# A change to a kernel

A Trainium2 kernel in Tile. Each change is traced through the code before it is run; then its result is given, and at the end why.

## The inputs

From the reference program:

~~~python
kernel_name = 'mk_gnn_preln_d1_gnn_r8_e6f850'
def setup_inputs(seed: int=0):
    np.random.seed(seed)
    _w = jnp.asarray
    def _rec_inputs():
        import jax
        import jax.numpy as jnp
        _gk = jax.random.key(seed)
        x = -0.000202 + 1 * jax.random.normal(jax.random.fold_in(_gk, 1), (12500, 128), jnp.float32)
        _s = jax.random.randint(jax.random.fold_in(_gk, 2), (200000,), 0, 12500, jnp.int32)
        _d = jax.random.randint(jax.random.fold_in(_gk, 3), (200000,), 0, 12500, jnp.int32)
        _loop = jnp.arange(12500, dtype=jnp.int32)
        src = jnp.concatenate([_s, _d, _loop])
        dst = jnp.concatenate([_d, _s, _loop])
        _o = jnp.argsort(dst, stable=True)
        src = src[_o]
        dst = dst[_o]
        edge_attr_20 = -8.62073e-06 + 0.999901 * jax.random.normal(jax.random.fold_in(_gk, 12), (412500, 20), jnp.float32)
        edge_weight = jax.random.uniform(jax.random.fold_in(_gk, 13), (412500,), jnp.float32, 0.0, 0.999999)
        return (x, src, dst, edge_attr_20, edge_weight)
    x, src, dst, edge_attr_20, edge_weight = _rec_inputs()
    def _L0_gnn_setup():
        import jax, jax.numpy as jnp
        import numpy as np
        N_ATOMS = 6250
        N_EDGES = 200000
        N_ATOM_BASIS = 128
        N_RBF = 20
        N_FILTERS = 128
        LOG2 = 0.6931471805599453
        def ssp(x):
            return jax.nn.softplus(x) - LOG2
        key = jax.random.key(seed)
        ks = jax.random.split(key, 16)
        x = jax.random.normal(ks[0], (N_ATOMS, N_ATOM_BASIS), dtype=jnp.float32)
        f_ij = jax.random.normal(ks[1], (N_EDGES, N_RBF), dtype=jnp.float32)
        rcut_ij = jax.random.uniform(ks[2], (N_EDGES,), dtype=jnp.float32)
        idx_i = jnp.sort(jax.random.randint(ks[3], (N_EDGES,), 0, N_ATOMS))
        idx_j = jax.random.randint(ks[4], (N_EDGES,), 0, N_ATOMS)
        s = lambda fi: 1.0 / np.sqrt(fi)
        W_in2f = jax.random.normal(ks[5], (N_ATOM_BASIS, N_FILTERS), dtype=jnp.float32) * s(N_ATOM_BASIS)
        W_f1 = jax.random.normal(ks[6], (N_RBF, N_FILTERS), dtype=jnp.float32) * s(N_RBF)
        b_f1 = jnp.zeros((N_FILTERS,), dtype=jnp.float32)
        W_f2 = jax.random.normal(ks[7], (N_FILTERS, N_FILTERS), dtype=jnp.float32) * s(N_FILTERS)
        b_f2 = jnp.zeros((N_FILTERS,), dtype=jnp.float32)
        W_o1 = jax.random.normal(ks[8], (N_FILTERS, N_ATOM_BASIS), dtype=jnp.float32) * s(N_FILTERS)
        b_o1 = jnp.zeros((N_ATOM_BASIS,), dtype=jnp.float32)
        W_o2 = jax.random.normal(ks[9], (N_ATOM_BASIS, N_ATOM_BASIS), dtype=jnp.float32) * s(N_ATOM_BASIS)
        b_o2 = jnp.zeros((N_ATOM_BASIS,), dtype=jnp.float32)
        return {'x': x, 'f_ij': f_ij, 'rcut_ij': rcut_ij, 'idx_i': idx_i, 'idx_j': idx_j, 'W_in2f': W_in2f, 'W_f1': W_f1, 'b_f1': b_f1, 'W_f2': W_f2, 'b_f2': b_f2, 'W_o1': W_o1, 'b_o1': b_o1, 'W_o2': W_o2, 'b_o2': b_o2}
    _L0_gnn_all = _L0_gnn_setup()
    _L0_gnn_in = {k: v for k, v in _L0_gnn_all.items() if k in ('W_in2f', 'W_f1', 'b_f1', 'W_f2', 'b_f2', 'W_o1', 'b_o1', 'W_o2', 'b_o2')}
    del _L0_gnn_all
    return {'x': x, 'src': src, 'dst': dst, 'edge_attr_20': edge_attr_20, 'edge_weight': edge_weight, 'L0_gnn_W_in2f': _L0_gnn_in['W_in2f'], 'L0_gnn_W_f1': _L0_gnn_in['W_f1'], 'L0_gnn_b_f1': _L0_gnn_in['b_f1'], 'L0_gnn_W_f2': _L0_gnn_in['W_f2'], 'L0_gnn_b_f2': _L0_gnn_in['b_f2'], 'L0_gnn_W_o1': _L0_gnn_in['W_o1'], 'L0_gnn_b_o1': _L0_gnn_in['b_o1'], 'L0_gnn_W_o2': _L0_gnn_in['W_o2'], 'L0_gnn_b_o2': _L0_gnn_in['b_o2']}
~~~

## The kernel

This version passes the check below. Parts that the changes do not touch are left out, as marked.

~~~python
import math
from contextlib import ExitStack
import concourse.bass as bass
import concourse.tile as tile
from concourse import mybir
from concourse.ap import dram_disjoint_views
from concourse.masks import make_identity
from concourse._compat import with_exitstack
F32 = mybir.dt.float32
BF16 = mybir.dt.bfloat16
F16 = mybir.dt.float16
I32 = mybir.dt.int32
AF = mybir.ActivationFunctionType
ALU = mybir.AluOpType
PSUM = bass.MemoryType.PSUM
P = 128
TG = 16
CH = 512
NCHUNK = TG * P // CH
QT = CH // P
SEGS = (59,39,30,27,19,14,8,8)
RW = P + 1
# ... lines 23 to 27 left out
UT = 7
# ... lines 29 to 33 left out
HQ = 7
PV = 120
WIN = PV * QT
SORTED = (6, 11, 16, 21, 25, 30, 35, 39, 43, 47, 51, 55, 60, 64, 69, 73, 78, 82, 87, 91, 96, 101, 105, 110, 115, 119, 124, 130, 135, 140, 145, 150)
# ... lines 38 to 42 left out
def sequence(n_edges):
    permuted = SORTED
    n = NPG + ceil_div(n_edges - NPG * NCHUNK * WIN, NCHUNK * CH)
    off, size = [], []
# ... lines 47 to 80 left out
):
    nc = tc.nc
    N, D = x.shape
    NGA, _, RBF, _ = f_t.shape
    permuted, NG, off, size = sequence(n_edges)
# ... lines 86 to 89 left out
    SUMT = ceil_div(N + P, P)
    parts = next(n for n in range(3, SUMT + 1) if SUMT % n == 0)
# ... lines 92 to 98 left out
    class Segment:
# ... lines 100 to 143 left out
        def read(self, b):
# ... lines 145 to 151 left out
    QN = QT * P
    NQ = ceil_div(N, QN)
    NC = NG * NCHUNK
    NPART = ceil_div(NC, P)
# ... lines 156 to 175 left out
    after = sbuf("after", [P, P], F16)
    rest_of = sbuf("rest_of", [P, P], F16)
    turn = sbuf("turn", [P, NCHUNK, QT])
    places = sbuf("places", [P, P])
# ... lines 180 to 191 left out
    segs = [Segment(k) for k in range(len(SEGS))]
# ... lines 193 to 199 left out
    ln = ctx.enter_context(tc.tile_pool(name="ln", bufs=2))
# ... lines 201 to 257 left out
    def ranges(psum):
        ends = ln.tile([P, 2, NPART], F32, name="ends", bufs=1)
# ... lines 260 to 269 left out
        nc.vector.tensor_reduce(worst, ends, axis=mybir.AxisListType.XY, op=ALU.max)
        nbad = psum.tile([P, QT, P], F32, name="nbad", tag="acc")[:1, 0, :1]
        nc.tensor.matmul(nbad, worst, ones, start=True, stop=True)
        nc.vector.tensor_copy(bad[:, NFLAG - 3:NFLAG - 2], nbad)
    def constants():
        early[0] = load_x(0)
# ... lines 276 to 289 left out
        nc.gpsimd.iota(places, pattern=[[1, P]], base=0, channel_multiplier=0,
                       allow_small_or_imprecise_dtypes=True)
# ... lines 292 to 306 left out
        nc.vector.scalar_tensor_tensor(after, ident, BIG, after, op0=ALU.mult, op1=ALU.add)
# ... lines 308 to 310 left out
    def permute_constants():
# ... lines 312 to 330 left out
        at = ln.tile([P, 1], F32, name="row_at", bufs=1)
# ... lines 332 to 337 left out
        ind = ln.tile([P, 5], F32, name="ind", bufs=1)
        nc.vector.tensor_scalar(ind, places[:, RBF:RBF + 5], at, None, op0=ALU.is_equal)
        for T in sels:
            edge_t = T * P
            half_t = edge_t / 2
            for t, (e0, e1, c) in enumerate(((1.0, 0.0, -edge_t), (0.5, 0.5, -half_t - 1.0),
# ... lines 344 to 347 left out
                w = ln.tile([P, 2], F32, name="sel_w", bufs=1)
# ... lines 349 to 359 left out
    def late_biases(psum):
        nc.vector.tensor_scalar(nbo1, bo1, -1.0, None, op0=ALU.mult)
        b12 = psum.tile([P, QT, P], F32, name="b12_out", tag="acc")[:, 0, :]
        nc.tensor.matmul(b12, bo1.to_broadcast([P, P]), wo2, start=True, stop=True)
        nc.vector.tensor_add(bo2, b12, bo2)
    early = {}
    quads = []
    def make_h(q, psum, halves=False):
        n = min(QT, NTILE - q * QT)
        xb = early.pop(q, None)
        if xb is None:
            xb = load_x(q)
            for _ in range(6 if halves else 3):
                yield
        st = ln.tile([P, QT, 6], F32, name="st")
        mv = ln.tile([P, QT, 2], F32, name="mv")
# ... lines 376 to 378 left out
        if halves:
            yield
        rs = ln.tile([P, QT], F32, name="rs")
# ... lines 382 to 384 left out
        ve = ln.tile([P, QT], F32, name="ve")
        nc.vector.tensor_scalar(ve[:, :n], mv[:, :n, 1], EPS, -0.5, op0=ALU.add, op1=ALU.mult)
        r2 = ln.tile([P, QT], F32, name="r2")
# ... lines 388 to 395 left out
        if halves:
            yield
        xps = psum.tile([P, QT, P], F32, name="xps", tag="acc")
        for i in range(n):
            nc.tensor.transpose(xps[:, i, :], xb[:, i, :], ident)
        if halves:
            yield
        xT = ln.tile([P, QT, P], F32, name="xT")
        nc.scalar.activation(xT[:, :n, :], xps[:, :n, :], AF.Relu)
        yield
        hps = psum.tile([P, QT, P], F32, name="hps", tag="acc")
        for i in range(n):
            nc.tensor.matmul(hps[:, i, :], xT[:, i, :], win, start=True, stop=True)
        if halves:
            yield
        left = ln.tile([P, QT, P], F32, name="left")
        nc.scalar.activation(left[:, :n, :], hps[:, :n, :], AF.Copy)
        hb = ln.tile([P, QT, 3, P], BF16, name="hb")
        nc.scalar.activation(hb[:, :n, 0, :], left[:, :n, :], AF.Copy)
        yield
        nc.vector.tensor_sub(left[:, :n, :], left[:, :n, :], hb[:, :n, 0, :])
        if halves:
            yield
        nc.scalar.activation(hb[:, :n, 1, :], left[:, :n, :], AF.Copy)
        yield
        nc.vector.tensor_sub(hb[:, :n, 2, :], left[:, :n, :], hb[:, :n, 1, :])
        for (b, rows), table in zip(tables, h3_t):
# ... lines 423 to 431 left out
            if q == NQ - 1:
# ... lines 433 to 449 left out
    def x_pieces(t0, n):
# ... lines 451 to 454 left out
        if full:
            pieces.append((P, slice(0, full), slice(n0, n0 + full * P)))
        if rest:
            pieces.append((rest, slice(full, n), slice(n0 + full * P, N)))
# ... lines 459 to 466 left out
    def finish(t0, n, sT, quad, psum, z, xo=None, bank=("v", 3)):
        pieces = x_pieces(t0, n)
        if xo is None:
# ... lines 470 to 480 left out
        v = psum.tile([P, QT, P], F32, name="v_out", tag=bank[0], bufs=bank[1])
# ... lines 482 to 490 left out
    def anyway(edge, quad, psum):
        before = edge.tile([P, P], F32, name="before", bufs=1)
# ... lines 493 to 495 left out
        none = edge.tile([P, SUMT // parts * P], F32, name="none", bufs=1)
        nc.vector.memset(none, 0.0)
        rows = sums[:, :].rearrange("(p a c) f -> a p (c f)", p=P, a=parts)
        for a in range(parts):
            nc.sync.dma_start(rows[a], none)
        with tc.For_i(0, NGA, 1) as g:
# ... lines 502 to 505 left out
            ends = []
            for name, t in (("src", src_t), ("dst", dst_t)):
                e = edge.tile([P, TG], I32, name=name)
                nc.sync.dma_start(e, t[:, bass.ds(g * TG, TG)])
                ends.append(e)
# ... lines 511 to 513 left out
            nc.vector.tensor_copy(src, ends[0])
            a = edge.tile([P, NCHUNK, CH], F32, name="a")
            r = edge.tile([P, NCHUNK, CH], F32, name="r")
            for c in range(NCHUNK):
                z = psum.tile([P, 2, CH], F32, name="z")[:, 0, :]
# ... lines 519 to 522 left out
            count = edge.tile([P, TG], F32, name="count")
            other = edge.tile([P, TG], F32, name="other")
            row = edge.tile([P, TG], I32, name="row")
            for t in range(TG):
                c, i = divmod(t, QT)
                nodes = psum.tile([P, P], F32, name="nodes")
                nc.tensor.transpose(nodes, src[:, t:t + 1].to_broadcast([P, P]), ident)
                same = quad.tile([P, P], F32, name="same")
# ... lines 531 to 533 left out
                nc.vector.scalar_tensor_tensor(mark, nodes, src[:, t:t + 1], before,
                                               op0=ALU.is_equal, op1=ALU.mult,
                                               accum_out=count[:, t:t + 1])
# ... lines 537 to 539 left out
                nc.vector.scalar_tensor_tensor(other[:, one], count[:, one], 0.0, other[:, one],
# ... lines 541 to 543 left out
                nc.gpsimd.indirect_dma_start(
                    out=near.rearrange("p k f -> p (k f)"), out_offset=None, in_=h3[:, :],
                    in_offset=bass.IndirectOffsetOnAxis(ap=ends[1][:, one], axis=0))
                v = psum.tile([P, P], F32, name="v", bufs=3)
# ... lines 548 to 554 left out
                acc = psum.tile([P, P], F32, name="acc")
                nc.tensor.matmul(acc, same, m, start=True, stop=True)
                o = quad.tile([P, P], F32, name="o")
                nc.scalar.activation(o, acc, AF.Copy)
# ... lines 559 to 561 left out
        for t0 in range(0, NTILE, QT):
# ... lines 563 to 565 left out
            tps = psum.tile([P, QT, P], F32, name="t_out", tag="nodes")
# ... lines 567 to 569 left out
            nc.scalar.activation(sT[:, :n, :], tps[:, :n, :], AF.Copy)
            z = psum.tile([P, 2, CH], F32, name="z_out", tag="z")[:, 0, :]
            for _ in finish(t0, n, sT[:, :n, :].rearrange("p c f -> p (c f)"), quad, psum, z):
                pass
    with tc.tile_pool(name="edge", bufs=2) as edge, tc.tile_pool(
        name="quad", bufs=3
    ) as quad, tc.tile_pool(name="psum", bufs=1, space=PSUM) as psum, tc.tile_pool(name="state_ps", bufs=1, space=PSUM) as state_ps:
        NB = 2
        SB = 8
        kept = {}
# ... lines 580 to 587 stand in the diff
                half = seg.tiles(b) * P // 2
                v = seg.views[VIEWS][seg.row(b):seg.row(e), :].rearrange(
                    "(r c) f -> r (c f)", c=half)
                for q in range(0, 2 * (e - b), P):
                    n = min(P, 2 * (e - b) - q)
                    for r in range(low, half - low, ZN * ZR):
                        w = min(ZN * ZR, half - low - r)
                        todo.append((
                            v[q:q + n, r * RW:(r + w) * RW].rearrange("r (k f) -> r k f", f=ZR * RW),
                            zero[:n, None, :].to_broadcast([n, w // ZR, ZR * RW]),
                            int(b != seg.b0)))
            full = (NBLK - 1) // BG * BG
            for b, e in ((0, seg.b0), (seg.b0, min(seg.b1, full)), (seg.b1, full)):
                if b < e:
                    put(b, e, seg.low)
            for b in range(full, NBLK):
# ... lines 604 to 606 left out
                for r in range(2):
                    r0 = seg.row(b) + r * half + low
                    todo.append((seg.views[VIEWS][r0:r0 + n * ZR, :]
                                 .rearrange("(q c) f -> q (c f)", c=ZR), zero[:n, :], 1))
            return todo
        class Group:
            def __init__(self, g):
                self.g = g
                self.seg = next(s for s in segs if s.g0 * NCHUNK <= g * NCHUNK < s.c1)
# ... lines 616 to 624 left out
                i = g - self.seg.g0
# ... lines 626 to 637 left out
                if g not in permuted:
# ... lines 639 to 654 left out
            def columns(self):
                if len(self.cols) == 3:
                    w, src_i, _ = self.cols
                    part = edge.tile([P, SB * TG], I32, name="part", bufs=1)
                    nc.vector.tensor_scalar(part[:, :w], src_i[:, :w], 7, None,
                                            op0=ALU.logical_shift_right)
                    blk = edge.tile([P, SB * TG], F32, name="blk")
                    nc.vector.tensor_copy(blk[:, :w], part[:, :w])
# ... lines 663 to 689 left out
            def hidden(self, c):
                z = psum.tile([P, 2, CH], F32, name="z")
# ... lines 692 to 696 left out
            def hidden_exp(self, c):
# ... lines 698 to 705 left out
            def blocks(self, c):
                inb = quad.tile([P, QT, NBLK], F16, name="inb", bufs=4)
                nc.vector.tensor_tensor(
                    inb, count_ps[:, None, :NBLK].to_broadcast([P, QT, NBLK]),
# ... lines 710 to 712 left out
            def rank(self, c):
# ... lines 714 to 716 left out
                    self.slot = edge.tile([P, TG], I32, name="slot", bufs=4)
# ... lines 718 to 720 left out
                for i, at in enumerate(seg.cleared):
# ... lines 722 to 724 left out
                    if i == 0:
                        self.limit(6 * len(segs), ALU.is_gt, seg.low, used[:, :, :seg.b1])
                    else:
                        self.limit(6 * len(segs) + 1, ALU.is_gt, seg.low,
                                   used[:, :, seg.b1:NBLK - 1])
                        self.limit(6 * len(segs) + 2, ALU.is_gt, seg.low_last,
# ... lines 731 to 734 left out
            def rank_end(self, c):
# ... lines 736 to 738 left out
                if self.g * NCHUNK + c == seg.c1 - 1:
                    self.pass_on()
                    i = 6 * segs.index(seg)
# ... lines 742 to 773 left out
                at = quad.tile([WP, CH], BF16, name="at")
# ... lines 775 to 777 left out
            def bias(self, c):
                v = psum.tile([P, QT, P], F32, name="v", bufs=3)
# ... lines 780 to 783 left out
                else:
                    nc.scalar.activation(v, spread(bf2, QT), AF.Copy)
# ... lines 786 to 797 left out
            def picked(self, c, ps):
                hg = quad.tile([P, QT, P], F32, name="hg", bufs=2)
                for i in range(QT):
                    j = c * QT + i
                    nc.scalar.activation(hg[:, i, :], ps[:, i, :], AF.Copy,
                                         scale=self.rcut[:, j:j + 1])
                return hg
            def message(self, c, v, hg):
                if c % 2 == 0:
                    kept["o"] = quad.tile([P, 2 * QT, RW], F32, name="o", bufs=4)
# ... lines 808 to 812 left out
                for i in range(QT):
                    j = c * QT + i
                    put = nc.gpsimd.indirect_dma_start(
# ... lines 816 to 822 left out
                    for names in due:
                        for name in names:
                            tc.add_manual_dep(
                                put.ins, name,
# ... lines 827 to 829 left out
        apart = segs[0].c1
        def quad_room():
            return quad.tile([P, QT, P], F32, name="xo", bufs=6).rearrange("p c f -> p (c f)")
        class Permuted(Group):
# ... lines 834 to 836 left out
            def rows(self, c):
# ... lines 838 to 841 left out
                if c % 2 == 0:
                    self.near_p = quad_room().bitcast(BF16)
# ... lines 844 to 847 left out
            def columns(self):
                pass
            def hidden(self, c):
                z = psum.tile([P, 2, CH], F32, name="z")
                ev = self.from_.ev[c // 2]
                for k in range(2):
                    for q in range(3):
                        nc.tensor.matmul(z[:, k, :], w1s[:, q, :], ev[:3 * WR, k, :],
# ... lines 856 to 860 left out
            def blocks(self, c):
                if c < NCHUNK - 1:
                    return
                for h in range(2):
# ... lines 865 to 867 left out
                    inb = quad.tile([P, QT, NBLK], F16, name="inb", bufs=4)
                    nc.vector.tensor_tensor(
                        inb, count_ps[:, None, :NBLK].to_broadcast([P, QT, NBLK]),
# ... lines 871 to 879 left out
            def rank_end(self, c):
# ... lines 881 to 895 left out
                if h and self.g == seg.here[-1] and seg is not sorts[-1]:
# ... lines 897 to 904 left out
            def window(self, c):
                self.at_w = self.from_.ev[c // 2][3 * WR:, c % 2, :]
# ... lines 907 to 914 left out
            def picked(self, c, ps):
                hg = quad.tile([P, QT, P], F32, name="hg", bufs=2)
                s = self.from_.scalars
                for i in range(QT):
                    j = c * QT + i
                    nc.scalar.activation(hg[:, i, :], ps[:, i, :], AF.Copy, scale=s[:, j, 0:1])
                return hg
            def message(self, c, v, hg):
                if c % 2 == 0:
                    kept["o"] = quad.tile([P, 2 * QT, RW], F32, name="o", bufs=4)
# ... lines 925 to 938 left out
                statics.append((fix[w * FIXED:(w + 1) * FIXED, :].rearrange("(t p) f -> p t f", p=P),
                                o[:, 2:, :]))
        statics = []
        class Permute:
            def __init__(self, g):
                self.g = g
                i = permuted.index(g)
# ... lines 946 to 973 stand in the diff
                if self.early:
                    a0 = rows_at + 5 * NC + 8 + self.w0 // NCHUNK % 2 * (256 + 2 * QB)
                    assert a0 + 256 + 2 * QB <= NTILE * P
                    col = early_room[:, a0:a0 + 256]
                    self.inb_room = early_room[:, a0 + 256:a0 + 256 + 2 * QB].bitcast(F16)
                else:
                    col = ln.tile([P, QT, P], F32, name="col", tag="left", bufs=2)
                    col = col.rearrange("p c f -> p (c f)")
                    self.inb_room = ln.tile([P, QT, 3, P], BF16, name="inb_r", tag="hb", bufs=2)
                    self.inb_room = self.inb_room.rearrange("p c k f -> p (c k f)").bitcast(F16)
# ... lines 984 to 986 left out
                self.part, self.inside = at(36).bitcast(I32), at(52).bitcast(I32)
                self.pc = at(68, 4 * TG).rearrange("p (t i) -> p t i", i=4)
                self.rel, self.blk, self.top, self.s, self.pos, self.diff = (
                    at(132 + i * TG) for i in range(6))
                self.o = at(132 + 6 * TG, TG // 2).bitcast(F16)
# ... lines 992 to 998 stand in the diff
                    t = t.rearrange("p c f -> p (c f)")
                self.slabs[c] = t
                nc.sync.dma_start(t.rearrange("p (j k i) -> p j k i", j=QT, k=4)[:, :, 0, :],
                                  p_f[self.w0 + c])
            def columns(self):
# ... lines 1004 to 1006 left out
                nc.vector.tensor_scalar(self.part, src, 7, None, op0=ALU.logical_shift_right)
                nc.vector.tensor_scalar(self.inside, src, P - 1, None, op0=ALU.bitwise_and)
                pc = self.pc
                nc.vector.tensor_copy(self.blk, self.part)
# ... lines 1011 to 1025 left out
            def blocks(self, j):
                if j < 3:
                    inb = self.inb_room[:, j * QB:(j + 1) * QB].rearrange("p (t b) -> p t b", b=NBLK)
                else:
                    inb = quad.tile([P, QT, NBLK], F16, name="inb", bufs=4)
                nc.vector.tensor_tensor(
                    inb, count_ps[:, None, :NBLK].to_broadcast([P, NCHUNK, NBLK]),
# ... lines 1033 to 1035 left out
            def count(self, j):
                self.acc = self.bank()[:, :QB]
                for i in range(j):
                    nc.tensor.matmul(self.acc, every, self.inb[i], start=i == 0, stop=False)
                nc.tensor.matmul(self.acc, after, self.inb[j], start=j == 0, stop=True)
            def top_of(self, j):
                nc.vector.tensor_reduce(self.top[:, j * NCHUNK:(j + 1) * NCHUNK],
                                        self.acc.rearrange("p (t b) -> p t b", b=NBLK),
                                        axis=mybir.AxisListType.X, op=ALU.max)
            def static(self):
# ... lines 1046 to 1048 left out
            def prefix(self):
                self.acc = self.bank()[:, :TG]
                nc.tensor.matmul(self.acc, after, self.o, start=True, stop=False,
                                 skip_group_check=True)
                for d in range(1, QT):
                    nc.tensor.matmul(self.acc[:, d * NCHUNK:], every, self.o[:, :TG - d * NCHUNK],
                                     start=False, stop=d == QT - 1, skip_group_check=True)
            def position(self):
                shift_by = float(CH - FIXED)
                nc.vector.scalar_tensor_tensor(self.diff, self.acc, -BIG - shift_by, self.s,
                                               op0=ALU.add, op1=ALU.subtract)
                nc.vector.tensor_tensor(most_over, most_over, self.acc, op=ALU.max)
# ... lines 1061 to 1063 left out
            def prepare(self, c):
                slab = self.slabs[c].rearrange("p (j k i) -> p j k i", j=QT, k=4)
# ... lines 1066 to 1068 left out
                nc.vector.tensor_copy(
                    slab[:, :, 0, RBF + 1:RBF + 5],
                    self.pc.rearrange("p (j c) i -> p j c i", c=NCHUNK)[:, :, c, :])
                for k in range(2):
                    nc.vector.tensor_sub(slab[:, :, k + 1, :], slab[:, :, k, :], top[:, :, k, :, 1])
                nc.vector.tensor_tensor(slab[:, :, 3, :],
                                        places[:, None, :WR].to_broadcast([P, QT, WR]),
                                        of_c(self.rel)[:, :, None].to_broadcast([P, QT, WR]),
                                        op=ALU.is_equal)
# ... lines 1078 to 1084 stand in the diff
                                            op0=ALU.is_equal)
# ... lines 1086 to 1099 stand in the diff
                    w, i = divmod(j, QT)
                    nc.tensor.matmul(self.acc[:, j, :],
                                     self.ev[w // 2][:3 * WR, w % 2, i * P:(i + 1) * P],
                                     sels[self.seg.T][:, w % 2 * 2 + i if i < 2 else 0, :],
                                     start=True, stop=True)
            def read(self):
                self.scalars = edge.tile([P, TG, 4], F32, name="scalars")
                nc.scalar.activation(self.scalars, self.acc, AF.Copy)
        permutes = {g: Permute(g) for g in permuted}
        def sorting(k, phase):
            for g, p in permutes.items():
                for f in p.plan.get((k - g * NCHUNK, phase), ()):
                    f()
        def all_moved():
            worst = ln.tile([P, 1], F32, name="worst_rel", bufs=1)
            nc.vector.tensor_reduce(worst, most_over, axis=mybir.AxisListType.X, op=ALU.max)
            nc.vector.tensor_scalar(worst, worst, BIG + CH - FIXED - 0.5, None, op0=ALU.is_gt)
            nbad = psum.tile([P, QT, P], F32, name="nbad", tag="acc")[:1, 0, :1]
            nc.tensor.matmul(nbad, worst, ones, start=True, stop=True)
            k = 6 * len(segs) + 3
            nc.vector.tensor_copy(bad[:, k:k + 1], nbad)
# ... lines 1121 to 1128 stand in the diff
                    T = seg.read(b)
                    n = next(n for n in range(self.size, 0, -1)
                             if n == 1 or n * T <= UT and b % self.size % n == 0
                             and b % self.size + n <= self.size
                             and b + n <= NBLK and seg.read(b + n - 1) == T)
                    k = ceil_div(T, UT)
# ... lines 1135 to 1137 left out
                self.m, self.to, self.acc, self.done = {}, {}, {}, []
                self.banks = [("acc", 1)]
            def load(self, u):
                if u >= len(self.units):
# ... lines 1142 to 1148 stand in the diff
                        m[:, :nb * n, :].rearrange("p (b t) f -> p b (t f)", b=nb),
                        self.seg.table[r:r + nb * T * P, :]
                        .rearrange("(b p t) f -> p b t f", p=P, t=T)[:, :, t0:t0 + n, :]
                        .rearrange("p b t f -> p b (t f)"))
                n = max(n, 0)
                if n < nt:
                    assert nb == 1
# ... lines 1156 to 1161 left out
            def compare(self, u):
                b0, nb, t0, nt = self.units[u]
                n = nb * nt
                to = edge.tile([P, UT, P], F32, name="to", bufs=4)
                k = max(0, min(nt, self.seg.tiles(b0) - t0)) * nb
                for p, a, e in ((P, 0, k), (self.seg.kw, k, n)):
                    if a < e:
                        nc.vector.tensor_tensor(
                            to[:p, a:e, :], count_ps[:p, None, :].to_broadcast([p, e - a, P]),
                            self.m[u][:p, a:e, P:].to_broadcast([p, e - a, P]), op=ALU.is_equal)
                self.to[u] = to
            def add(self, u):
                b0, nb, t0, nt = self.units[u]
                m, to = self.m.pop(u), self.to.pop(u)
                for j in range(nb * nt):
# ... lines 1177 to 1189 stand in the diff
                    p = P if t < self.seg.tiles(b) else self.seg.kw
                    nc.tensor.matmul(self.acc[b // self.size][:, i, :], m[:p, j, :P], to[:p, j, :],
                                     start=t == 0, stop=t == self.seg.read(b) - 1)
                    if t == self.seg.read(b) - 1 and (i == self.size - 1 or b == NBLK - 1):
                        self.done.append(b)
                        owed.append(self)
            def ends(self, u):
                b0, nb, t0, nt = self.units[u]
                b = b0 + nb - 1
                return t0 + nt == self.seg.read(b) and (b % self.size == self.size - 1 or b == NBLK - 1)
            def keep(self):
                for b in self.done:
                    b0 = b // self.size * self.size
                    acc = self.acc.pop(b // self.size)
# ... lines 1204 to 1206 left out
                    if self.seg is segs[0]:
                        nc.scalar.activation(sums_b, acc[:, :b + 1 - b0, :], AF.Copy)
                    else:
                        nc.vector.tensor_add(sums_b, sums_b, acc[:, :b + 1 - b0, :])
                self.done = []
        groups = {}
        LG, LW, LR, LZ = 10, 6, 6, 4
        def of(k):
            return groups[k // NCHUNK], k % NCHUNK
# ... lines 1216 to 1222 stand in the diff
                make(*of(j))
                made[name] = j
        def pairs(make):
            return lambda g, c: None if c % 2 else make(g, c)
        def rows(g, c):
            g.rows(c)
        def blocks(g, c):
            if c == 0:
                g.columns()
            g.blocks(c)
        def hidden(g, c):
            g.hidden(c)
        def hidden_exp(g, c):
            g.hidden_exp(c)
# ... lines 1237 to 1251 left out
        def step(k, units=(), aside=()):
            def has(j):
                return 0 <= j < NCH
            group((k + LG) // NCHUNK)
            part("rows", min(k + LW, 2 * k + 3, NEXT if k < NEXT - 3 else NCH), rows)
# ... lines 1257 to 1268 stand in the diff
            if k == permuted[-1] * NCHUNK:
                all_moved()
            if has(k + 1):
                g, c = of(k + 1)
# ... lines 1273 to 1276 left out
            if has(k + 2):
                g, c = of(k + 2)
                ps[k + 2] = psum.tile([P, QT, P], F32, name="picked", tag="v", bufs=3)
                g.pick(c, ats.pop(k + 2), ps[k + 2])
                if k + 2 > 0:
                    bs[k + 2] = g.bias(c)
            part("window", k + 3, window)
            for c in owed:
# ... lines 1285 to 1296 stand in the diff
            part("blocks", min(k + LR + 1, 2 * k + 3), blocks)
            for r in tops:
# ... lines 1299 to 1306 stand in the diff
            for r in ready[:-1]:
                for _ in r:
                    pass
            for r in ready[-1:]:
                next(r, None)
                tops.append(r)
            sorting(k, "ready")
            for c, u in units:
                c.load(u + AHEAD)
        zeros = {}
        units = {}
        collects = [Collect(seg) for seg in segs]
        AHEAD = 3
        clears = [(seg, d) for seg in segs for d in clear(seg)]
        jobs = [(segs[0], 0), *((seg, 1) for seg in segs)]
        due = [seg.cleared[i] - 12 + 2 * (seg is not segs[0]) for seg, i in jobs]
        todo = [sum(seg is s and (d[2] == i or s is not segs[0]) for s, d in clears)
                for seg, i in jobs]
        t0, i = 0, 0
        while i < len(jobs):
            j = max(range(i, len(jobs)), key=lambda j: sum(todo[i:j + 1]) / (due[j] - t0))
            n = sum(todo[i:j + 1])
            for m in range(n):
                zeros.setdefault(t0 + m * (due[j] - t0) // n, []).append(clears.pop(0))
            t0, i = due[j], j + 1
        at = [seg.c1 + 9 for seg in segs[:-1]]
        work = [sum(seg.read(b) for b in range(NBLK)) for seg in segs[:-1]]
# ... lines 1334 to 1343 left out
        for i, c in enumerate(collects[:-1]):
            for u, (_, nb, _, nt) in enumerate(c.units):
                pos = max(pos, at[i])
                todo.append((int(pos), c, u))
                pos += nb * nt / rate[i]
        i, k = 0, todo[0][0]
        while i < len(todo):
            ends = 0
            units[k] = []
            while i < len(todo) and todo[i][0] <= k and len(units[k]) < 2:
                _, c, u = todo[i]
# ... lines 1355 to 1361 stand in the diff
            pending = []
            for q, xo in homes:
                n = min(QT, NTILE - q * QT)
# ... lines 1365 to 1367 left out
                pending.append((xo, pieces))
# ... lines 1369 to 1379 left out
        XK = (permuted[-1] + 2) * NCHUNK
        assert XK < NCH - 50
        def early_homes():
            for q in range(NX):
                if q < 6:
                    yield q, quad.tile([P, QT, P], F32, name="xo", bufs=6)
                elif q < 12:
                    yield q, ln.tile([P, QT, P], F32, name="xo", tag=("xb", "xT", "left")[q // 2 - 3],
                                     bufs=2)
                else:
                    t = ln.tile([P, QT, 3, P], BF16, name="xo", tag="hb", bufs=2)
                    yield q, as_quad(t.rearrange("p c k f -> p (c k f)")[:, :2 * CH].bitcast(F32))
        def late_homes():
            t = None
# ... lines 1394 to 1400 stand in the diff
                        t = edge.tile([P, NCHUNK, CH], BF16, name="xr", tag="rel", bufs=3)
                        t = t.rearrange("p c e -> p (c e)").bitcast(F32)
                    else:
# ... lines 1404 to 1406 left out
        def rest():
# ... lines 1408 to 1421 left out
            yield from ranges(psum)
            late_biases(psum)
        def side():
            others = rest()
            for i in range(1000):
                if i % HQ == 0 and 2 + i // HQ < NQ:
                    quads.append(make_h(2 + i // HQ, psum, True))
# ... lines 1429 to 1431 left out
                if i >= 5 and next(others, 1) and not quads and 2 + i // HQ >= NQ:
                    return
                yield
                for m in list(quads):
                    if next(m, 1):
                        quads.remove(m)
                yield
        with tc.manual_schedule():
            constants()
            nc.scalar.activation(count_ps, places, AF.Copy)
            h = [make_h(q, psum) for q in range(2)]
            next(h[0])
            next(h[0])
            relative(0)
            shift(0)
            group(0)
            early[1] = load_x(1)
            next(h[0])
            part("hidden", 0, hidden)
            part("blocks", 0, blocks)
            next(h[0])
            ready = ranks(0)
            next(ready)
            next(h[0])
            part("exp", 0, hidden_exp)
            part("log", 0, hidden_log)
            next(ready, None)
            made["rank"] = 0
            next(h[0])
            part("rows", 1, rows)
# ... lines 1462 to 1467 left out
            for k in range(-3, max(NCH, max(units) + 1)):
                for seg, d in zeros.get(k, ()):
                    seg.clears[d[2]].append(nc.sync.dma_start(*d[:2]).ins.name)
                now = units.get(k, ())
                for c, u in now:
                    if u == 0:
                        for i in range(AHEAD):
                            c.load(i)
                step(k, now, [aside] if k > NEXT - 3 else ())
# ... lines 1477 to 1493 left out
            over = psum.tile([P, QT, P], F32, name="over", tag="acc")[:1, 0, :1]
# ... lines 1495 to 1504 left out
            last.banks = [("acc", 1), ("v", 3)]
            z = psum.tile([P, 2, CH], F32, name="z_out", tag="z")
            outs = []
            for q in range(NQ):
                n = min(QT, NTILE - q * QT)
                sT = kept["agg"][:, q * QT:q * QT + n, :].rearrange("p c f -> p (c f)")
                outs.append(finish(q * QT, n, sT, quad, psum, z[:, q % 2, :], xs[q]))
            def stages(q):
                for d in (1, 2, 3, 4, 5):
                    if 0 <= q - d < NQ:
                        next(outs[q - d], None)
            for u in range(AHEAD + 1):
                last.load(u)
# ... lines 1518 to 1520 left out
            for u in range(len(last.units)):
                last.load(u + AHEAD + 1)
# ... lines 1523 to 1535 left out
            for q in range(q, NQ + 5):
                stages(q)
    missed = nc.values_load(flag[0:1, 0:1], min_val=0, max_val=P)
    with tc.If(missed > 0):
        with tc.tile_pool(name="any_e", bufs=2) as edge, tc.tile_pool(
            name="any_q", bufs=2
        ) as quad, tc.tile_pool(name="any_ps", bufs=1, space=PSUM) as psum:
            anyway(edge, quad, psum)
_WEIGHTS = ["W_in2f", "W_f1", "b_f1", "W_f2", "b_f2", "W_o1", "b_o1", "W_o2", "b_o2"]
def kernel(**inputs):
# ... lines 1546 to 1551 left out
    permuted, n_groups, off, length = sequence(n_edges)
    size = TG * P
    pad = -n_edges % size
# ... lines 1555 to 1562 left out
    def chunks(a, mode="constant"):
        a = np.asarray(a)
        out = np.zeros((n_groups * NCHUNK, CH) + a.shape[1:], a.dtype)
        for c, (e, n) in enumerate(zip(off, length)):
# ... lines 1567 to 1569 left out
            elif mode == "spread":
                out[c, n:] = np.arange(CH - n) * P % x.shape[0]
        return out
    def windows(a, fill=0):
        a = np.asarray(a)
        out = np.full((len(permuted) * NCHUNK, QT, P) + a.shape[1:], fill, a.dtype)
        for i, g in enumerate(permuted):
# ... lines 1577 to 1580 left out
    p_f = np.zeros((len(permuted) * NCHUNK, P, QT, WR), np.float32)
    p_f[..., :n_rbf] = windows(edge_attr).transpose(0, 2, 1, 3)
    p_f[..., n_rbf] = windows(inputs["edge_weight"]).transpose(0, 2, 1)
    p_i = np.zeros((len(permuted), P, 2 * TG + NCHUNK), np.int32)
    for i, a in enumerate((windows(inputs["src"], 1 << 20), windows(inputs["dst"]))):
        a = a.reshape(len(permuted), NCHUNK, QT, P).transpose(0, 3, 2, 1)
        p_i[:, :, i * TG:(i + 1) * TG] = a.reshape(len(permuted), P, TG)
# ... lines 1588 to 1606 left out
    args = [
        nc.dram_tensor(f"in_{k}", a.shape, mybir.dt.from_np(a.dtype), kind="ExternalInput").ap()
        for k, a in arrays.items()
    ]
    args.append(nc.dram_tensor("out_0", x.shape, F32, kind="ExternalOutput").ap())
# ... lines 1612 to 1615 left out
~~~

## The check

Each version is built for the chip and then run in the instruction-level simulator with its race detector on. The run must end, and the outputs must be finite and agree with the reference within bounds. A version can fail by a data race, a semaphore race, a deadlock, NaN or inf, wrong values, a read of memory that it has not written, or a refusal by the build. The simulator fills memory that was never written with NaN and refuses most reads of bytes that still belong to an earlier tile. Tile gives a tile its slot at its first write; tiles of one tag take their slots in the order in which the code first writes them, while other ready work may be reordered; a deadlock over slots is found when the kernel is built.

## Change 1, to the kernel above

~~~diff
--- before.py
+++ after.py
@@ -580,8 +580,8 @@
         NEXT = table_of.index(1) - 1
         free = state_ps.tile([P, CH], F32, name="free")[:, :QB]
         free_v = free.rearrange("p (t b) -> p t b", b=NBLK)
-        bank = state_ps.tile([P, QT, P], F32, name="count_ps")
-        count_ps, room_ps = bank[:, 0, :], bank[:, 1:, :]
+        bank = state_ps.tile([P, CH], F32, name="count_ps")
+        count_ps, room_ps = bank[:, :P // 2].bitcast(F16), bank[:, P // 2:]
         def clear(seg):
             todo = []
             def put(b, e, low):
@@ -946,28 +946,31 @@
                 self.w0 = i * NCHUNK
                 self.seg = next(s for s in segs if g in s.here)
                 self.early = (g + 1) * NCHUNK < apart
-                assert self.early or g * NCHUNK - 18 > NEXT + HQ * NQ - 6
+                assert self.early or g * NCHUNK - 19 > NEXT + HQ * NQ - 6
                 self.slabs, self.hot, self.ev, self.inb = {}, {}, {}, {}
                 self.plan = plan = {}
                 def put(at, phase, f, *args):
                     plan.setdefault((at, phase), []).append(lambda: f(*args))
-                put(-18, "ready", self.load)
-                put(-17, "ready", self.columns)
+                put(-19, "ready", self.load)
+                put(-18, "ready", self.columns)
                 for j in range(NCHUNK):
-                    put(-17 + j, "ready", self.blocks, j)
-                    put(-16 + j, "product", self.count, j)
-                    put(-15 + j, "taken", self.top_of, j)
-                    put(-13 + j, "ready", self.slab, j)
-                put(-12, "ready", self.static)
-                put(-11, "product", self.prefix)
-                put(-10, "taken", self.position)
+                    put(-18 + j, "ready", self.blocks, j)
+                    put(-17 + j, "product", self.count, j)
+                    put(-16 + j, "taken", self.top_of, j)
+                    put(-14 + j, "ready", self.slab, j)
+                put(-13, "ready", self.static)
+                put(-12, "product", self.prefix)
+                put(-11, "taken", self.position)
                 for c in range(NCHUNK):
-                    put(-10 + c, "ready", self.prepare, c)
-                    put(-9 + c, "product", self.move, c)
+                    put(-11 + c, "ready", self.prepare, c)
+                    put(-9 + c // 2 * 2, "product", self.move, c)
+                for c in range(0, NCHUNK, 2):
                     put(-8 + c, "moved", self.moved, c)
                 put(-5, "product", self.extract)
-                put(-4, "moved", self.read)
+                put(-4, "taken", self.read)
             def bank(self):
+                if not self.early:
+                    return room_ps
                 t = psum.tile([P, QT, P], F32, name="acc_p", tag="acc")
                 return t.rearrange("p c f -> p (c f)")
             def load(self):
@@ -992,7 +995,7 @@
                 nc.sync.dma_start(self.ints, p_i[self.w0 // NCHUNK])
             def slab(self, c):
                 if self.early:
-                    t = edge.tile([P, UT, RW], F32, name="m", bufs=6).rearrange("p u f -> p (u f)")
+                    t = edge.tile([P, UT, RW], F32, name="m", bufs=5).rearrange("p u f -> p (u f)")
                     t = t[:, :QT * P]
                 else:
                     t = ln.tile([P, QT, P], F32, name="slab", tag=("xb", "xT")[c % 2], bufs=2)
@@ -1078,7 +1081,7 @@
                 hot = []
                 for j in range(QT):
                     if j % 2 == 0:
-                        to = edge.tile([P, 2 * CH], BF16, name="hot")
+                        to = edge.tile([P, 2 * CH], BF16, name="hot", bufs=4)
                     h = to[:, j % 2 * CH:(j % 2 + 1) * CH]
                     at = j * NCHUNK + c
                     nc.vector.tensor_scalar(h, slots_of, self.pos[:, at:at + 1], None,
@@ -1086,14 +1089,15 @@
                     hot.append(h)
                 self.hot[c] = hot
             def move(self, c):
-                self.acc = self.bank()
+                if c % 2 == 0:
+                    self.z = psum.tile([P, 2, CH], F32, name="z")
                 parts = self.slabs.pop(c).bitcast(BF16).rearrange("p (j n h) -> p j n h", j=QT, h=2)
                 for j, h in enumerate(self.hot.pop(c)):
-                    nc.tensor.matmul(self.acc, parts[:, j, :, 1], h, start=j == 0, stop=j == QT - 1)
+                    nc.tensor.matmul(self.z[:, c % 2, :], parts[:, j, :, 1], h, start=j == 0,
+                                     stop=j == QT - 1)
             def moved(self, c):
-                if c % 2 == 0:
-                    self.ev[c // 2] = quad_room().bitcast(BF16).rearrange("p (w e) -> p w e", w=2)
-                nc.scalar.activation(self.ev[c // 2][:, c % 2, :], self.acc, AF.Copy)
+                self.ev[c // 2] = quad_room().bitcast(BF16).rearrange("p (w e) -> p w e", w=2)
+                nc.scalar.activation(self.ev[c // 2], self.z, AF.Copy)
             def extract(self):
                 self.acc = self.bank()[:, :TG * 4].rearrange("p (j i) -> p j i", i=4)
                 for j in range(TG):
@@ -1121,8 +1125,7 @@
         class Collect:
             def __init__(self, seg):
                 self.seg = seg
-                self.size = QT if seg is segs[-1] else QT - 1
-                self.twin = seg.g0 > permuted[-1] + 1
+                self.size = QT
                 self.units = []
                 b = 0
                 while b < NBLK:
@@ -1142,7 +1145,7 @@
                     return
                 b, nb, t0, nt = self.units[u]
                 T, r = self.seg.tiles(b), self.seg.row(b)
-                m = edge.tile([P, UT, RW], F32, name="m", bufs=6)
+                m = edge.tile([P, UT, RW], F32, name="m", bufs=5)
                 n = min(nt, T - t0)
                 if n > 0:
                     nc.sync.dma_start(
@@ -1177,13 +1180,6 @@
                     b, t = b0 + j // nt, t0 + j % nt
                     i = b % self.size
                     if i == 0 and t == 0:
-                        turns.append(b)
-                    if i == 0 and t == 0 and self.size < QT:
-                        if self.twin and len(turns) % 2:
-                            self.acc[b // self.size] = psum.tile([P, QT, P], F32, name="acc")
-                        else:
-                            self.acc[b // self.size] = room_ps
-                    elif i == 0 and t == 0:
                         tag, bufs = self.banks[b // QT % len(self.banks)]
                         self.acc[b // QT] = psum.tile([P, QT, P], F32, name="acc", tag=tag,
                                                       bufs=bufs)
@@ -1216,7 +1212,6 @@
         hgs, ats, vs, bs = {}, {}, {}, {}
         compared = []
         owed = []
-        turns = []
         made = {}
         def part(name, upto, make):
             for j in range(made.get(name, -1) + 1, min(upto, NCH - 1) + 1):
@@ -1257,12 +1252,13 @@
             for out_, in_ in statics:
                 nc.sync.dma_start(out_, in_)
             statics.clear()
+            sorting(k, "moved")
             part("log", min(k + LZ - 2, made["exp"]), pairs(hidden_log))
+            part("exp", min(k + LZ - 1, made["hidden"]), pairs(hidden_exp))
             if has(k):
                 g, c = of(k)
                 g.message(c, vs.pop(k), hgs.pop(k))
             if aside:
-                sorting(k, "moved")
                 sorting(k, "taken")
             for m in aside:
                 next(m, None)
@@ -1285,12 +1281,12 @@
                 c.keep()
             owed.clear()
             if not aside:
-                sorting(k, "moved")
                 sorting(k, "taken")
+            part("hidden", k + LZ, pairs(hidden))
+            sorting(k, "product")
             for c, u in compared:
                 c.add(u)
             compared.clear()
-            sorting(k, "product")
             for c, u in units:
                 c.compare(u)
                 compared.append((c, u))
@@ -1299,8 +1295,6 @@
                 for _ in r:
                     pass
             tops.clear()
-            part("exp", min(k + LZ - 1, made["hidden"]), pairs(hidden_exp))
-            part("hidden", k + LZ, pairs(hidden))
             upto = max(made["rank"], min(k + LR, 2 * k + 3))
             ready = [ranks(j) for j in range(made["rank"] + 1, upto + 1)]
             made["rank"] = upto
@@ -1355,7 +1349,7 @@
                 units[k].append((c, u))
                 i += 1
                 ends += c.ends(u)
-                if ends > c.twin:
+                if ends:
                     break
             k += 1
         def x_ahead(homes):
@@ -1394,7 +1388,7 @@
             for q in range(NX, NQ):
                 i = (q - NX) % 2
                 if NX + 6 <= q < NX + 8:
-                    t = edge.tile([P, 2 * CH], BF16, name="xh", tag="hot").bitcast(F32)
+                    t = edge.tile([P, 2 * CH], BF16, name="xh", tag="hot", bufs=4).bitcast(F32)
                     i = 0
                 elif i == 0:
                     if q < NX + 6:
~~~

### Trace

1. Hunks in order.
 - `bank` becomes `[P, CH]` F32. `count_ps` is its first 64 words viewed as F16, and `room_ps` the other 448 words.
 - The `Permute` plan moves one step earlier, moves are paired, `read` moves to "taken", and `bank()` returns `room_ps` for late groups.
 - Tag `m` goes from 6 to 5 buffers; tag `hot` gets 4.
 - `move` writes one `z` tile per two chunks, and `moved` copies it in one ACT instruction.
 - `Collect` uses `self.size = QT` and drops `twin` and `turns`, so its accumulators come from tag `acc`.
 - `step` reorders moved, exp, hidden, product and add.
 - The unit planner breaks at the first end. `xh` gets `bufs=4`.

2. `room_ps` size. N is 12500, so blocks of 128 nodes number 98, and NCHUNK is 16*128/512 = 4. `free` is cut to `[:, :QB]` and viewed with `b=NBLK`, which fits QB = 4*98 = 392 when NBLK is 98. `count` takes `self.bank()[:, :QB]`. The old room, 3*128 = 384 words, would be too small. The new one holds 448, which explains halving `count_ps`. `prefix` and `extract` take 64 words each. The extent closes.

3. Does a matmul with `start=True` in `room_ps` damage `count_ps` in the same bank? The Trainium skill's PSUM page says that such a matmul clears has_written bits over the bank and leaves data alone. Nothing accumulates on `count_ps`, so its bytes stay. DVE reads of `count_ps` against PE writes are two engines on one bank; both views belong to one tile, whose same-bank pairs are serialized. This closes.

4. Who writes the new `count_ps`? The unchanged line is `nc.scalar.activation(count_ps, places, AF.Copy)`. `places` is `[P, P]` and F32. Previously the output was 128 F32 words. Now it is 64 words under `.bitcast(F16)`, 128 two-byte elements, so the shapes still agree. The numbers 0 to 127 are exact in F16, so precision is no concern.

 The operand is different in kind: ScalarE writes a two-byte dtype into PSUM at a static address. The PSUM page lists ScalarE writes as 4-byte dtypes, states the rule as an ISA assert on a write whose start address is in PSUM, and reports that the back end's verifier checks it too. It escapes only at a register-held offset. Here the offset is fixed, and the output is neither a PE transpose nor a 4-byte view. The printed code gives no other writer.

 Were it to run, the page's measurement for ACT to FP16 with step 1 is that each word keeps only the odd element and the other half becomes 0. `count_ps` would be 1, 0, 3, 0 and so on, and every `is_equal` in `compare` would be affected. Neither branch is benign; the build rule comes first.

5. Reads of the F16 view. `blocks` uses `count_ps[:, None, :NBLK]` and `compare` uses `count_ps[:p, None, :]`, both one PSUM input on VectorE. Reads of any dtype are allowed at element alignment. These are legal.

6. `z` life, one two-bank slot. LZ is 4. At even k `hidden` writes `z` for chunk k+4; at k+1 `exp` runs before `hidden` and "product", and reads it. For group g the first move pair is at 4g-9, odd, in "product", after that `exp`. `moved` is at 4g-8, first in the step and before that step's `hidden`. The second pair is at 4g-7 and 4g-6. Uses alternate, provided the left-out body of `hidden_exp` is the last reader. `ev[0]` exists from 4g-8 and `hidden` needs it at 4g-4; `ev[1]` from 4g-6, needed at 4g-2. `extract` at 4g-5 follows both.

7. `prepare` at 4g-11+c against moves at 4g-9 and 4g-7: chunks 0 and 1 are prepared at -11 and -10, 2 and 3 at -9 and -8. Two `hot` tiles per chunk make four before the first pair. Chunk 2 is prepared in "ready" of -9, after "product" of -9 consumed chunks 0 and 1. Four slots suffice.

8. `room_ps` between late groups: spacing is at least 4 groups, 16 steps. The next group's `count` at -17 falls at this group's -1, after `read` at -4. Within a group, `count` j in "product" at -17+j is read in "taken" at -16+j, before the next "product". This closes.

9. `acc` with one buffer. Late sorting no longer uses it, but `Collect` now holds it from `i == 0 and t == 0` until `keep`, over four blocks. `all_moved` still takes `nbad` from tag `acc` at k = 150*4 = 600. Group boundaries are 59, 98, 128, 155, so segment 2 ends at chunk 512 and its collection starts near 521. If a four-block sum is open at 600, `nbad` on PE waits for a release whose later `add` and `keep` come after it in code order: a cycle. The rate lines (1334 to 1343) are left out, so an open sum at exactly 600 is likely but not provable from the print.

10. The assert `g * NCHUNK - 19 > NEXT + HQ * NQ - 6` at g = 60 with NQ = 25 reads 221 > NEXT + 169, taking `apart` as 236. NEXT's value is not printed; this stays open without evidence of failure.

11. Ranking. The two-byte ScalarE write into PSUM in step 4 rests wholly on printed lines and on a stated legality rule at a static address, on every schedule. The slot cycle in step 9 is the second candidate and rests on left-out pacing. The forecast is a refusal by the build over the F16 output of the `count_ps` copy.

Verdict before the run: the build refuses it (chance of passing: 22 in 100).

### Result

The version deadlocked.

~~~text
DeadlockException: Deadlock detected!
Tile nbad_43541 (needed by I-43542, InstMatmult from kernel.py::1122) is waiting for a slot of tag 'acc' of pool 'psum' (bufs=1); all of that tag's slots are held by acc_43266.
Tile m_43669 (needed by I-43670, InstDMACopy from kernel.py::1151) is waiting for a slot of tag 'm' (without tag= or offset=, a tile's tag is its name) of pool 'edge' (bufs=5); all of that tag's slots are held by m_43285, m_43351, m_43448, m_43514, m_43586.
If the tiles on a line above must be live at the same time, raise bufs= for their tag or give some of them another tag.
  line 1606, in kernel: with tile.TileContext(nc) as tc:
~~~

## Trying a fix

Step 9 found this cycle: `nbad_43541`, from line 1122 in `all_moved`, needs the single `acc` slot that `acc_43266` holds for an open block sum. The five held `m` tiles likely wait behind it. The count needs storage outside `acc`; `room_ps` is idle by then.

~~~diff
--- before.py
+++ after.py
@@ -1119,5 +1119,5 @@
             nc.vector.tensor_reduce(worst, most_over, axis=mybir.AxisListType.X, op=ALU.max)
             nc.vector.tensor_scalar(worst, worst, BIG + CH - FIXED - 0.5, None, op0=ALU.is_gt)
-            nbad = psum.tile([P, QT, P], F32, name="nbad", tag="acc")[:1, 0, :1]
+            nbad = room_ps[:1, :1]
             nc.tensor.matmul(nbad, worst, ones, start=True, stop=True)
             k = 6 * len(segs) + 3
~~~

The last sorted group, 150, reads `room_ps` at step 596, and `all_moved` runs at 600, so its one word needs no slot and overwrites nothing live. `start=True` leaves the data of `count_ps` alone. No space is added. Two hidden risks remain: the two-byte ScalarE write of step 4, and five `m` buffers in the last collection, whose loop is partly left out. They keep the chance moderate. Chance of passing: 60 in 100.

The patched version was refused by the build.

~~~text
DOES NOT COMPILE: (Activation: I-202)Source Kernel "kernel:"File "kernel.py",line 1435 [INTERNAL_ERROR] [NCC_IXCG864] ISA check failed
 6# 0x00005583EB20D59B in bin/walrus_driver
[cut]
~~~

### A second try, on top of the first

The run shows the first fault gone: no `acc` deadlock is reported, and a fault it hid now shows. The message, cut at its end, refuses Activation I-202 at line 1435 with NCC_IXCG864, "ISA check failed". That line is the `count_ps` copy questioned in step 4. The change set it off by making `count_ps` a `.bitcast(F16)` view, so ScalarE writes a two-byte dtype to PSUM at a static address. A repair can fill the same 64 words through a four-byte write and keep the F16 reads. Converting `places` to F16 in SBUF and copying its F32 view supplies this. Each word holds an odd number's F16 code in its high half, from 0x3C00 to 0x57F0, so it is a normal fp32 value and copies exactly. No other printed write targets a two-byte PSUM view.

~~~diff
--- before.py
+++ after.py
@@ -1433,5 +1433,7 @@
         with tc.manual_schedule():
             constants()
-            nc.scalar.activation(count_ps, places, AF.Copy)
+            codes = ln.tile([P, P], F16, name="codes", tag="left", bufs=2)
+            nc.vector.tensor_copy(codes, places)
+            nc.vector.tensor_copy(count_ps.bitcast(F32), codes.bitcast(F32))
             h = [make_h(q, psum) for q in range(2)]
             next(h[0])
~~~

The PSUM output is now F32 with 64 words on both sides, which meets the write rule, and the halves read back as 0 to 127. `codes` fits in tag `left`, whose tiles hold 512 words, and is released after its one read, so no space is added and no slot cycle arises. The remaining risk is a fault in the simulated run that the refusal hid, such as the new `z` order or left-out readers of `count_ps`. Chance of passing: 77 in 100.

The patched version passed the check.

The runs confirm both repairs: the first removed the deadlock, and the second, by a four-byte write, the build's refusal. The final pass, not on a chip, shows no further fault with five `m` buffers and the new `z` order. The patch cures both faults and keeps the whole change. It costs an SBUF conversion on VectorE and ties `nbad` to the bank of `count_ps`. Calling `all_moved` after the step loop is another possible place, untested.

## Why change 1 failed

Slots of one tag are given in the order in which the code first writes their tiles, and a slot comes free only after its tile's last use. Protection had come from the smaller `self.size` of every segment but the last: an open sum went to `room_ps` or, on alternate turns under `twin`, to a tile named `acc`, which by its name is of tag `acc` too. `twin` held only for segments past the last sorted group, so no such sum was open when `all_moved` ran.

The second rule is the write rule of the Trainium skill's PSUM page: a ScalarE or VectorE write that starts in PSUM needs a four-byte dtype at a static address. Reads have no such limit. Before the change `count_ps` was F32, so its writer was legal.

On a chip. The build stops while the instructions are being ordered, so no program exists and nothing reaches a chip.

The trace in hindsight. Both suspects of the trace were real. Step 9 reached the cycle. The pace, and so the block open at 600, was unprinted, so its "likely" was the right word.

Step 4 was right about the F16 write, and the second run confirmed its refusal by the build. Step 11 ranked the two in the wrong order: Tile finds a slot cycle while it orders instructions, before the back end checks any operand, so step 11 forecast the result that could show only second.

Step 2 is wrong on one number: `prefix` takes `self.bank()[:, :TG]`, which is 16 words, and only `extract` takes 64. Both fit in the 448 words, so its conclusion stands.

Steps 5, 6, 7 and 8 hold, and the patched version keeps the lines that they clear.

To carry over. When a change moves a long-lived accumulator into a one-slot tag, list every other tile of that tag issued between its first write and its release, one-off checks such as `all_moved` included. An instruction that only the back end refuses should be ranked apart from a cycle that Tile itself finds while ordering: both may be real, and the cycle is reported first. When a view changes dtype, check its unchanged writer as well as its readers.
